# A change to a kernel

A Trainium2 kernel in Tile for eight cores. Each change is traced through the code before it is run; then its result is given, and at the end why.

## The inputs

From the reference program:

~~~python
kernel_name = 'mk_conv_preact_d2_conv_nchw128_r2_6216d5'
~~~

The reference program's inputs, by name, type and shape, before any split over the cores:

~~~text
x: bfloat16 [2, 64, 128, 128]
L0_conv_e0b0c1: bfloat16 [64, 64, 3, 3]
L0_conv_e0b0c2: bfloat16 [64, 64, 3, 3]
L0_conv_e0b1c1: bfloat16 [64, 64, 3, 3]
L0_conv_e0b1c2: bfloat16 [64, 64, 3, 3]
L0_conv_e1b0c1: bfloat16 [64, 64, 3, 3]
L0_conv_e1b0c2: bfloat16 [64, 64, 3, 3]
L0_conv_e1b0ds: bfloat16 [64, 64, 1, 1]
L0_conv_e1b1c1: bfloat16 [64, 64, 3, 3]
L0_conv_e1b1c2: bfloat16 [64, 64, 3, 3]
L0_conv_e2b0c1: bfloat16 [64, 64, 3, 3]
L0_conv_e2b0c2: bfloat16 [64, 64, 3, 3]
L0_conv_e2b0ds: bfloat16 [64, 64, 1, 1]
L0_conv_e2b1c1: bfloat16 [64, 64, 3, 3]
L0_conv_e2b1c2: bfloat16 [64, 64, 3, 3]
L0_conv_dec0w: bfloat16 [64, 64, 2, 2]
L0_conv_dec1w: bfloat16 [64, 64, 2, 2]
L1_conv_w_off: bfloat16 [18, 64, 3, 3]
L1_conv_b_off: bfloat16 [18]
L1_conv_w_def: bfloat16 [64, 64, 3, 3]
~~~

## The kernel

This version passes the check below. Parts that the changes do not touch are left out, as marked.

~~~python
from contextlib import ExitStack
import numpy as np
import concourse.bass as bass
import concourse.tile as tile
from concourse import dve_ops, mybir
from concourse.masks import make_identity
# ... lines 7 to 12 stand in the diff
BN = float(1.0 / np.sqrt(1.0 + 0.001))
# ... lines 14 to 19 stand in the diff
WPAIRS = [("e0b0c1", "e0b0c2"), ("e0b1c1", "e0b1c2"), ("e1b0c1", "e2b0c1"),
          ("e1b0c2", "e1b1c1"), ("e1b1c2", "e2b0c2"), ("e2b1c1", "e2b1c2")]
def input_shard_spec():
    return {"x": ("core_a", None, None, None)}
def kernel(tc, ins, outs):
    ET = mybir.EngineType
    with tc.manual_schedule(engines={ET.PE, ET.Activation, ET.DVE, ET.Pool, ET.SP}), ExitStack() as keep:
        _body(tc, ins, outs, keep)
def _body(tc, ins, outs, keep):
    nc = tc.nc
    x, out = ins["x"], outs[0]
    W = lambda n: ins["L0_conv_" + n]
    V, A, P, T = nc.vector, nc.scalar, nc.gpsimd, nc.tensor
    kp = keep.enter_context(tc.sbuf_pool(name="keep", bufs=1))
    conv_pools = ExitStack()
    cp = conv_pools.enter_context(tc.sbuf_pool(name="const", bufs=1))
    ap = conv_pools.enter_context(tc.sbuf_pool(name="act", bufs=1))
    tp = conv_pools.enter_context(tc.sbuf_pool(name="tmp", bufs=2))
    pT = conv_pools.enter_context(tc.tile_pool(name="psT", bufs=3, space=PS))
    pC = conv_pools.enter_context(tc.tile_pool(name="psC", bufs=4, space=PS))
# ... lines 40 to 43 left out
    def load_pair(a, b, eng):
        t = cp.tile([128, 576], BF, name="wn_" + a)
# ... lines 46 to 48 left out
    load_pair(*WPAIRS[0], A)
    load_pair(*WPAIRS[1], nc.sync)
    b_sp = nc.sync.partition_id() % 4
    pid_v = V.partition_id()
    pid_a = A.partition_id()
    def rows_of(start, n):
        return x[0, :, bass.ds(start, n), :].rearrange("c (i p) w -> p c i w", p=2)
    own = nc.sync.snap(b_sp * 32, min_val=0, max_val=96)
    top = nc.sync.snap((b_sp * 32 + 124) % 128, min_val=0, max_val=124)
    bot = nc.sync.snap((b_sp * 32 + 32) % 128, min_val=0, max_val=124)
    for p in range(2):
        nc.sync.dma_start(out=xr[p * 64:(p + 1) * 64, 2:18, :], in_=rows_of(own, 32)[p])
    load_pair(*WPAIRS[2], A)
# ... lines 62 to 67 left out
    wds = cp.tile([128, 64], BF, name="wds")
    nc.sync.dma_start(out=wds[0:64, :], in_=W("e1b0ds").rearrange("o i a b -> o (i a b)"))
    nc.sync.dma_start(out=wds[64:128, :], in_=W("e2b0ds").rearrange("o i a b -> o (i a b)"))
    wdec = cp.tile([128, 2, 256], BF, name="wdec")
    for n in range(2):
        for h in range(2):
            nc.sync.dma_start(out=wdec[h * 64:(h + 1) * 64, n, :], in_=W("dec%dw" % n).rearrange("c o k l -> c (o k l)"))
    wdefn = cp.tile([64, 576], BF, name="wdefn")
    nc.sync.dma_start(out=wdefn[:], in_=ins["L1_conv_w_def"].rearrange("o i a b -> o (i a b)"))
    woffn = cp.tile([32, 576], BF, name="woffn")
    nc.sync.dma_start(out=woffn[0:18, :], in_=ins["L1_conv_w_off"].rearrange("o i a b -> o (i a b)"))
    Lb = cp.tile([128, 64], BF, name="Lb")
    bo = ins["L1_conv_b_off"].rearrange("(k t) -> t k", t=2)
    ident = kp.tile([128, 128], BF, name="ident")
    mav = cp.tile([128, 128], F32, name="mav")
    smat = cp.tile([32, 2, 32, 2], F32, name="smat")
    L1 = cp.tile([128, 10, 2, 3, 128], BF, name="L1")
    L2 = cp.tile([128, 2, 3, 3, 128], BF, name="L2")
    Loff = cp.tile([128, 2, 3, 64], BF, name="Loff")
    Lds = cp.tile([128, 2, 2, 128], BF, name="Lds")
    Ldec = cp.tile([128, 2, 2, 2, 128], BF, name="Ldec")
    Wp = kp.tile([128, 4, 64], BF, name="Wp")
    W8 = kp.tile([128, 2, 64], BF, name="W8")
    def zero(t, eng=P):
        n = len(t.shape)
        letters = "abcdef"[:n - 1]
        fl = t.rearrange("p %s -> p (%s)" % (" ".join(letters), " ".join(letters))) if n > 2 else t
# ... lines 95 to 106 left out
    P.affine_select(out=smat[:], in_=smat[:], pattern=[[0, 2], [1, 32], [0, 2]],
                    compare_op=ALU.is_equal, fill=0.0, base=0, channel_multiplier=-1)
# ... lines 109 to 118 left out
    V.tensor_add(out=tmpm[:, 0:1], in0=oh[:, 0:1], in1=oh[:, 4:5])
    V.tensor_add(out=tmpm[:, 1:2], in0=oh[:, 3:4], in1=oh[:, 7:8])
    V.memset(mk[:], 1.0)
    for c0, src in ((0, 0), (2, 1)):
        V.tensor_scalar(out=mk[:, c0:c0 + 1], in0=tmpm[:, src:src + 1], scalar1=-1.0, scalar2=1.0, op0=ALU.mult, op1=ALU.add)
    V.tensor_copy(out=mk[0:64, 1:2], in_=mk[0:64, 0:1])
    V.tensor_copy(out=mk[64:128, 3:4], in_=mk[64:128, 2:3])
# ... lines 126 to 128 left out
        V.tensor_scalar(out=t[:], in0=mk[:], scalar1=v, scalar2=None, op0=ALU.mult)
        mkc[nm] = t
    lowm = cp.tile([128, 1], F32, name="lowm")
    V.reduce_sum(out=lowm[:], in_=ident[:].rearrange("p (h j) -> p h j", h=2)[:, :, 18:36], axis=mybir.AxisListType.XY)
    V.tensor_scalar(out=lowm[:], in0=lowm[:], scalar1=-1.0, scalar2=None, op0=ALU.mult)
# ... lines 134 to 140 left out
    def transposed(w, np_, typ):
        ps = pT.tile([128, 3, 128], BF, name="pst")
# ... lines 143 to 149 left out
    def prep_parts(pair):
# ... lines 151 to 164 left out
        def g1(e):
# ... lines 166 to 168 left out
        def g2(e):
# ... lines 170 to 179 left out
    def prep_def(e):
        pdf = pT.tile([128, 9, 64], BF, name="pst")
        vd = wdefn[:].rearrange("p (i t) -> p t i", t=9)
        for k in range(9):
            for h in range(2):
                T.transpose(pdf[h * 64:h * 64 + 64, k, :], vd[:, k, :], ident[0:64, 0:64])
        for h in range(2):
            hp = slice(h * 64, h * 64 + 64)
            for o, i in ((Wp[hp], pdf[hp, h:8:2, :]), (W8[hp, h, :], pdf[hp, 8, :])):
                if e is A:
                    A.activation(o, i, AF.Copy, scale=-1.0)
                else:
                    V.tensor_scalar(out=o, in0=i, scalar1=-1.0, scalar2=None, op0=ALU.mult)
    def prep_off(typ):
        def f(e):
            p = transposed(woffn, 18, typ)
            for rows, a, rout in {0: [(slice(0, 128), 0, 0)], 1: [(slice(0, 128), 1, 1)],
                                  2: [(slice(0, 64), 1, 0), (slice(64, 128), 0, 1)]}[typ]:
                sv_ = p[rows, :, 0:18].rearrange("p x (k t) -> p x t k", t=2)
                for set_ in range(3):
                    ev(e, Loff[rows, a, :, set_ * 18 + rout * 9:set_ * 18 + rout * 9 + 9], sv_[:, :, 1 if set_ < 2 else 0, :])
        return f
    def keep_warm(n):
        pw = pC.tile([128, 512], F32, name="pc")
        for _ in range(n):
            T.matmul(pw[:], L1[:, 0, 0, 0, :], L1[:, 0:2].rearrange("p n a k m -> p (n a k m)")[:, 0:512], start=True, stop=True)
    pm = pM.tile([128, 128], F32, name="pm")
    sm2 = smat[:].rearrange("g a b c -> g (a b c)")
    T.matmul(pm[:], sm2, sm2, start=True, stop=True)
    A.activation(mav[:], pm[:], AF.Copy, scale=1.0 / 16)
    pp = prep_parts(WPAIRS[0])
    pp[0](A), pp[1](V), pp[2](A)
    for f in prep_parts(WPAIRS[1]):
        f(A)
    def to_e2(mv, name):
        V.scalar_tensor_tensor(out=mv[:, 1:2], in0=mv[:, 0:1], scalar=mv[:, 0:1], in1=mv[:, 1:2], op0=ALU.mult, op1=ALU.add)
    img = V.snap((pid_v // 4) * 4, min_val=0, max_val=4)
    def group_stats(slots, off, name):
        sg = cp.tile([128, 4, 2], F32, name=name + "s")
        V.tensor_copy(out=sg[:], in_=slots(bass.ds(img + off if off else img, 4)))
        pm_ = pM.tile([128, 128], F32, name="pm")
        T.matmul(pm_[:, 0:8], mav[:], sg[:].rearrange("p a b -> p (a b)"), start=True, stop=True)
        g = cp.tile([128, 4], F32, name=name)
        V.reduce_sum(out=g[:, 0:2], in_=pm_[:, 0:8].rearrange("p (a b) -> p b a", b=2), axis=mybir.AxisListType.X)
        V.scalar_tensor_tensor(out=g[:, 2:3], in0=g[:, 0:1], scalar=g[:, 0:1], in1=g[:, 1:2], op0=ALU.mult, op1=ALU.subtract)
        V.tensor_scalar(out=g[:, 2:3], in0=g[:, 2:3], scalar1=0.0, scalar2=None, op0=ALU.min)
        A.activation(g[:, 3:4], g[:, 2:3], AF.Sqrt, bias=epst[:], scale=-1.0)
        V.reciprocal(out=g[:, 1:2], in_=g[:, 3:4])
        return g[:, 0:1], g[:, 1:2]
    st = cp.tile([128, 4, 6], F32, name="st")
    for q in range(4):
        V.bn_stats(out=st[:, q, :], in_=xr[:, 2 + 4 * q:6 + 4 * q, :].rearrange("p a b -> p (a b)"))
    mv1 = cp.tile([128, 2], F32, name="mv1")
    V.bn_aggr(out=mv1[:], in_=st[:].rearrange("p a b -> p (a b)"))
    to_e2(mv1, "sq1")
    mva = cp.tile([128, 8, 2], F32, name="mva")
    with tc.collective(replica_groups=GROUPS, shared_outs=[mva[:]], sems=1) as cc:
        (recv,) = cc.sems
        inc = cc.remote_dma_broadcast_einops(mva[:], mv1[:], remote_sem=recv, repeat="R p f -> S p R f")
        cc.wait_inc(recv, inc, acquire=[mva[:]])
    X1 = act_tile(18, 128, "X1")
    H2 = act_tile(17, 128, "H2")
    F0 = act_tile(23, 128, "F0")
    for f in prep_parts(WPAIRS[2]):
        f(A)
    pp3 = prep_parts(WPAIRS[3])
    pp3[0](A)
    keep_warm(5)
    mu1, rstd1 = group_stats(lambda d: mva[:, d, :], 0, "g1")
    rm = cp.tile([128, 2], F32, name="rm")
    for j, c0 in ((0, 0), (1, 2)):
        V.tensor_mul(out=rm[:, j:j + 1], in0=rstd1, in1=mk[:, c0:c0 + 1])
    for lo, hi, sc in ((0, 2, rm[:, 0:1]), (2, 6, rstd1), (6, 12, rstd1), (12, 18, rstd1), (18, 20, rm[:, 1:2])):
        V.tensor_scalar(out=X0[:, lo:hi, 1:129], in0=xr[:, lo:hi, :], scalar1=mu1, scalar2=sc, op0=ALU.subtract, op1=ALU.mult)
# ... lines 254 to 259 stand in the diff
    def halo_bufs(buf, w, name):
        own_n = buf.shape[1] - 7
        src = ap.tile([128, 10, 4, w], BF, name=name + "s")
        dst = ap.tile([128, 10, 4, w], BF, name=name + "d")
        zero(src[:])
        for e in (0, 9):
            zero(dst[:, e])
        return buf, w, own_n, src, dst
    halo0 = halo_bufs(F0, 128, "hx0")
    for n in range(2):
        for rin in range(2):
            h = slice(rin * 64, rin * 64 + 64)
            for l in range(2):
                P.tensor_copy(out=Ldec[h, n, rin, l, :].rearrange("p (k o) -> p k o", k=2),
                              in_=wdec[h, n, :].rearrange("p (o k l) -> p l k o", k=2, l=2)[:, l])
    E1 = [act_tile(n, 64, "E1_%d" % n) for n in (11, 10, 9, 15)]
    halo1 = halo_bufs(E1[3], 64, "hx1")
    E2 = [act_tile(n, 32, "E2_%d" % n) for n in (7, 6, 5, 4)]
# ... lines 278 to 283 stand in the diff
    hs = ap.tile([128, 10, 256], BF, name="hs")
    hd = ap.tile([128, 10, 256], BF, name="hd")
    zero(hs[:])
    for e in (0, 9):
        zero(hd[:, e])
    for set_ in range(3):
        for r in range(2):
            nc.sync.dma_start(out=Lb[0:1, set_ * 18 + r * 9:set_ * 18 + r * 9 + 9], in_=bo[1 if set_ < 2 else 0].unsqueeze(0))
    P.memset(Lb[32:33, 0:36], 1.0)
    kxi = cp.tile([65, 12, 3], I32, name="kxi")
    P.iota(kxi[64:65], pattern=[[0, 12], [1, 3]], base=-1, channel_multiplier=0)
    P.tensor_copy(out=Lb[64:65, 0:36], in_=kxi[64:65].rearrange("p a b -> p (a b)"))
    xo = cp.tile([128, 3, 128], BF, name="xo")
    zero(xo[:])
    P.memset(xo[0:1], 1.0)
    P.memset(xo[64:65], 1.0)
    xi = cp.tile([33, 3, 128], I32, name="xi")
    P.iota(xi[32:33], pattern=[[0, 3], [1, 128]], base=0, channel_multiplier=0)
    P.tensor_copy(out=xo[32:33], in_=xi[32:33])
    negqi = cp.tile([128, 1], I32, name="negqi")
    P.iota(negqi[:], pattern=[[0, 1]], base=0, channel_multiplier=-1)
    negq = kp.tile([128, 1], F32, name="negq")
    P.tensor_copy(out=negq[:], in_=negqi[:])
    sv = cp.tile([128, 2, 18], F32, name="sv")
    for h in range(2):
# ... lines 309 to 318 stand in the diff
        for i, n in groups:
            ps = pC.tile([128, 512], F32, name="pc")
            pv = ps[:, 0:n * w].rearrange("p (a b) -> p a b", a=n)
            lst = mms(i, n)
            for j, (l, r) in enumerate(lst):
                T.matmul(pv, l, r, start=(j == 0), stop=(j == len(lst) - 1))
            ev_fn(i, n, pv)
            for _ in range(fe):
                if fill:
                    fill.pop(0)(V)
    def split(n, g):
        return [(i, min(g, n - i)) for i in range(0, n, g)]
    def mm_s1(ci, src, w):
        return lambda i, n: [(L1[:, ci, a, kx, :], src[:, i + a:i + a + n, kx:kx + w]) for a in range(2) for kx in range(3)]
    def ev_relu(dst, w, scale, masks, off=0):
        key = "bn" if scale == BN else "bn2"
        def f(i0, n, pv):
            j = 0
            while j < n:
                if i0 + j in masks:
                    m = masks[i0 + j]
                    A.activation(dst[:, off + i0 + j, 1:w + 1], pv[:, j, :], AF.Relu, scale=mkc[key][:, m:m + 1])
                    j += 1
                    continue
                k = j
                while k < n and i0 + k not in masks:
                    k += 1
                A.activation(dst[:, off + i0 + j:off + i0 + k, 1:w + 1], pv[:, j:k, :], AF.Relu, scale=scale)
                j = k
        return f
    def ev_res(dst, w, res, roff, masks, off=0):
        def f(i0, n, pv):
            j = 0
            while j < n:
                k = j + 1
                s0 = BIG
                if i0 + j in masks:
                    m = masks[i0 + j]
                    s0 = mkc["big"][:, m:m + 1]
                else:
                    while k < n and i0 + k not in masks:
                        k += 1
                V.custom_op(dve_ops.TENSOR_ADD_SAT, out=dst[:, off + i0 + j:off + i0 + k, 1:w + 1], in0=pv[:, j:k, :],
                                    in1=res[:, i0 + j + roff:i0 + k + roff, 1:w + 1], s0=s0, s1=0.0)
                j = k
        return f
    def halo_send(h):
        buf, w, own_n, src, dst = h
        V.tensor_copy(out=src[:, bass.ds(pid_v + 2, 1), :, :], in_=buf[:, own_n:own_n + 4, 1:w + 1].unsqueeze(1))
        A.activation(src[:, bass.ds(pid_a, 1), 0:3, :], buf[:, 4:7, 1:w + 1].unsqueeze(1), AF.Copy)
        sf = src[:].rearrange("p a b c -> p a (b c)")
        df = dst[:].rearrange("p a b c -> p a (b c)")
        with tc.collective(replica_groups=GROUPS, shared_outs=[df[:, 1:9]], sems=1) as cc:
            (recv,) = cc.sems
            inc = cc.remote_dma_broadcast_einops(df[:, 1:9], sf[:, 1:9], remote_sem=recv, rearrange="R p S f -> S p R f")
            cc.wait_inc(recv, inc, acquire=[df[:, 1:9]])
    def halo_recv(h):
        buf, w, own_n, src, dst = h
        V.tensor_scalar(out=buf[:, 0:4, 1:w + 1].unsqueeze(1), in0=dst[:, bass.ds(pid_v, 1), :, :], scalar1=mk[:, 0:1], scalar2=None, op0=ALU.mult)
        A.activation(buf[:, own_n + 4:own_n + 7, 1:w + 1].unsqueeze(1), dst[:, bass.ds(pid_a + 2, 1), 0:3, :], AF.Copy, scale=mk[:, 2:3])
# ... lines 379 to 382 left out
    c4 = mm_s1(s1i("e0b1c2"), H2, 128), ev_res(F0, 128, X1, 1, {}, off=4)
# ... lines 384 to 386 left out
    fill.pop(0)(A)
    V.scalar_tensor_tensor(out=x2f[:], in0=F0[:, 4:20, 1:129], scalar=BN, in1=xr[:, 2:18, :], op0=ALU.mult, op1=ALU.add)
    def level(net, src, bufs, w, names, ns, halo):
        hb, y1, h2, o = bufs
        n0, n1, n2, n3 = ns
        def mm_s2(i, n):
            return [(L2[:, net, a, kx, :], src[:, 2 * i + a:2 * i + a + 2 * n - 1:2, kx:kx + 2 * w:2]) for a in range(3) for kx in range(3)]
# ... lines 394 to 414 left out
    V.tensor_scalar(out=f1s[:], in0=F1[:, 4:12, 1:65], scalar1=BN * BN2, scalar2=None, op0=ALU.mult)
    level(1, F1, E2, 32, ("e2b0c2", "e2b1c1", "e2b1c2"), (7, 6, 5, 4), halo1)
    Q = E2[3]
# ... lines 418 to 424 left out
        V.tensor_add(out=D0[:, 4 * h:4 * h + 4], in0=t0[:, 4 * h:4 * h + 4], in1=f1s[:, 4 * h:4 * h + 4])
    x2 = kp.tile([128, 16, 128], BF, name="x2")
    sums = cp.tile([128, 2, 4], F32, name="sums")
    sqd = tp.tile([128, 512], BF, name="sqd")
    v2 = lambda t: t.rearrange("p a (b c) -> p a b c", b=2)
    mv2 = cp.tile([128, 2], F32, name="mv2")
    mvb = cp.tile([128, 8, 2], F32, name="mvb")
    with tc.collective(replica_groups=GROUPS, shared_outs=[hd[:, 1:9], mvb[:]], sems=2) as cc:
        rows_sem, stat_sem = cc.sems
        for q in (0, 3, 1, 2):
            pd1 = pC.tile([128, 512], F32, name="pc")
            pv = pd1[:].rearrange("p (j r w l) -> p r l j w", j=2, r=2, w=64)
            for j, (r, l) in enumerate(((0, 0), (0, 1), (1, 0), (1, 1))):
                T.matmul(pv[:, r, l], Ldec[:, 1, r, l, :], D0[:, 2 * q:2 * q + 2, :], start=(j == 0), stop=(j == 3), skip_group_check=True)
            xq = x2[:, 4 * q:4 * q + 4, :]
            V.scalar_tensor_tensor(out=xq, in0=pd1[:].rearrange("p (a b) -> p a b", a=4), scalar=0.0, in1=x2f[:, 4 * q:4 * q + 4, :],
                                   op0=ALU.max, op1=ALU.add, accum_out=sums[:, 0, q:q + 1])
            if q == 3:
                V.tensor_copy(out=v2(hs[:, bass.ds(pid_v, 1), :]), in_=x2[:, 0:2, :].unsqueeze(1))
                V.tensor_copy(out=v2(hs[:, bass.ds(pid_v + 2, 1), :]), in_=x2[:, 14:16, :].unsqueeze(1))
                inc_r = cc.remote_dma_broadcast_einops(hd[:, 1:9], hs[:, 1:9], remote_sem=rows_sem, rearrange="R p S f -> S p R f")
            A.activation(sqd[:], xq.rearrange("p a b -> p (a b)"), AF.Square, accum_out=sums[:, 1, q:q + 1])
        keep_warm(14)
        V.reduce_sum(out=mv2[:], in_=sums[:], axis=mybir.AxisListType.X)
        V.tensor_scalar(out=mv2[:], in0=mv2[:], scalar1=1.0 / 2048, scalar2=None, op0=ALU.mult)
        inc_s = cc.remote_dma_broadcast_einops(mvb[:], mv2[:], remote_sem=stat_sem, repeat="R p f -> S p R f")
        cc.wait_inc(rows_sem, inc_r, acquire=[hd[:, 1:9]])
        cc.wait_inc(stat_sem, inc_s, acquire=[mvb[:]])
    mu2, rstd2 = group_stats(lambda d: mvb[:, d, :], 0, "g2")
    keep_warm(12)
    rm2 = cp.tile([128, 2], F32, name="rm2")
    for j, c0 in ((0, 0), (1, 2)):
        V.tensor_mul(out=rm2[:, j:j + 1], in0=rstd2, in1=mk[:, c0:c0 + 1])
    def norm2(lo, hi):
        V.tensor_scalar(out=X2n[:, lo + 2:hi + 2, 1:129], in0=x2[:, lo:hi, :], scalar1=mu2, scalar2=rstd2, op0=ALU.subtract, op1=ALU.mult)
    V.tensor_scalar(out=X2n[:, 0:2, 1:129].unsqueeze(1), in0=v2(hd[:, bass.ds(pid_v, 1), :]), scalar1=mu2, scalar2=rm2[:, 0:1], op0=ALU.subtract, op1=ALU.mult)
    norm2(0, 12)
    norm2(12, 16)
    V.tensor_scalar(out=X2n[:, 18:20, 1:129].unsqueeze(1), in0=v2(hd[:, bass.ds(pid_v + 2, 1), :]), scalar1=mu2, scalar2=rm2[:, 1:2], op0=ALU.subtract, op1=ALU.mult)
    wpm = kp.tile([128, 2, 9, 128], BF, name="wpm")
    px_eng = [nc.sync, A]
    def offsets(i):
        ps = pC.tile([128, 512], F32, name="pc")
        for h in range(2):
            pv = ps[h * 64:h * 64 + 64, 0:384].rearrange("p (a b) -> p a b", a=3)
            T.matmul(pv, Lb[:], xo[:], start=True, stop=False, skip_group_check=True)
        for j, (a, kx) in enumerate([(a, kx) for a in range(2) for kx in range(3)]):
            for h in range(2):
                pv = ps[h * 64:h * 64 + 64, 0:384].rearrange("p (a b) -> p a b", a=3)
                p0 = i + a + 1 + 8 * h
                T.matmul(pv, Loff[:, a, kx, :], X2n[:, p0:p0 + 3, kx:kx + 128], start=False, stop=(j == 5), skip_group_check=True)
        pv = ps[:, 0:384].rearrange("p (a b) -> p a b", a=3)
        hi = tp.tile([128, 3, 128], BF, name="hi")
        A.activation(hi[:], pv, AF.Copy)
        V.tensor_scalar(out=wpm[:, 0, i:i + 3], in0=hi[:], scalar1=0.0, scalar2=1.0, op0=ALU.max, op1=ALU.min)
        V.tensor_scalar(out=wpm[:, 1, i:i + 3], in0=hi[:], scalar1=0.0, scalar2=-1.0, op0=ALU.min, op1=ALU.max)
        V.scalar_tensor_tensor(out=rt[:, i:i + 3, :], in0=hi[:], scalar=lowm[:], in1=pv, op0=ALU.mult, op1=ALU.add)
    def store_w(c, engs):
        n = 0
        for half in range(2):
            for par in range(2):
                p0 = 2 * c + 1 - par
                r = half * 64 + 36 + par * 9
                engs[n % len(engs)].dma_start(out=wd[c, :, :, par, half, :], in_=wpm[r:r + 9, :, p0:p0 + 2, :].rearrange("k s i x -> k s (i x)"))
                n += 1
    offsets(0)
    store_w(0, [nc.sync, P])
    offsets(3)
    offsets(6)
    conv_pools.close()
    with (
        tc.tile_pool(name="psX", bufs=2, space=PS) as pX,
        tc.tile_pool(name="psS", bufs=3, space=PS) as pS,
        tc.tile_pool(name="psO", bufs=1, space=PS) as pO,
        tc.sbuf_pool(name="du", bufs=4) as du,
        tc.sbuf_pool(name="dB", bufs=7) as dB,
        tc.sbuf_pool(name="do", bufs=2) as do,
        tc.sbuf_pool(name="dw", bufs=1) as dw,
# ... lines 503 to 509 stand in the diff
                nc.sync.dma_start(out=wbs[c][32 * g:32 * g + 1], in_=wd[c, 3 * g:3 * g + 3].rearrange("k s a h x -> k (s a h x)").unsqueeze(0))
        steps = [(c, ks) for c in range(4) for ks in ((0, 1), (2, 3), (4, 5), (6, 7), (8,))]
        taps = [(c, k) for c, ks in steps for k in ks]
# ... lines 513 to 518 stand in the diff
        def pixel_major(j0, n, e):
            px_ = pS.tile([128, 8, 128], BF, name="ps")
# ... lines 521 to 591 stand in the diff
                inc = cc.remote_dma_broadcast_einops(oa[:], ob[:], remote_sem=recv, repeat="R p f -> S p R f")
                cc.wait_inc(recv, inc, acquire=[oa[:]])
            for half in range(2):
# ... lines 595 to 600 stand in the diff
        stage_a()
# ... lines 602 to 618 stand in the diff
~~~

## The check

Each version is built for the chip and then run in the instruction-level simulator with its race detector on. The run must end, and the outputs must be finite and agree with the reference within bounds. A version can fail by a data race, a semaphore race, a deadlock, NaN or inf, wrong values, a read of memory that it has not written, or a refusal by the build. The simulator fills memory that was never written with NaN and refuses most reads of bytes that still belong to an earlier tile. Tile gives a tile its slot at its first write; tiles of one tag take their slots in the order in which the code first writes them, while other ready work may be reordered; a deadlock over slots is found when the kernel is built.

## Change 1, to the kernel above

~~~diff
--- before.py
+++ after.py
@@ -7,6 +7,7 @@
 F32 = mybir.dt.float32
 BF = mybir.dt.bfloat16
 I32 = mybir.dt.int32
+U32 = mybir.dt.uint32
 AF = mybir.ActivationFunctionType
 ALU = mybir.AluOpType
 PS = bass.MemoryType.PSUM
@@ -14,6 +15,7 @@
 BN2 = BN * BN
 BIG = 3.0e38
 GROUPS = [list(range(8))]
+PAD = 136
 NPE = 2
 S1 = ["e0b0c1", "e0b0c2", "e0b1c1", "e0b1c2", "e1b0c2", "e1b1c1", "e1b1c2", "e2b0c2", "e2b1c1", "e2b1c2"]
 S2 = ["e1b0c1", "e2b0c1"]
@@ -254,6 +256,65 @@
     pp3[1](A)
     pp3[2](A)
     keep_warm(4)
+    code = kp.tile([128, 324], F32, name="code")
+    iox = kp.tile([128, 128], BF, name="iox")
+    pair2 = kp.tile([128, 64], BF, name="pair2")
+    pcol = kp.tile([128, 8], F32, name="pcol")
+    zrow = kp.tile([128, 64], BF, name="zrow")
+    ones = kp.tile([128, 1], F32, name="ones")
+    def far_constants():
+        ci = cp.tile([128, 324], I32, name="codei")
+        P.iota(ci[:], pattern=[[1, 324]], base=1, channel_multiplier=324)
+        P.tensor_copy(out=code[:], in_=ci[:])
+        xi2 = cp.tile([128, 128], I32, name="xi2")
+        P.iota(xi2[:], pattern=[[1, 128]], base=0, channel_multiplier=0)
+        P.tensor_copy(out=iox[:], in_=xi2[:])
+        P.tensor_tensor(out=pair2[:], in0=ident[:, 0:64], in1=ident[:, 64:128], op=ALU.add)
+        P.memset(zrow[:], 0.0)
+        P.memset(ones[:], 1.0)
+        col = lambda j: pcol[:, j:j + 1]
+        V.tensor_scalar(out=col(0), in0=negq[:], scalar1=-1.0, scalar2=None, op0=ALU.mult)
+        V.tensor_scalar(out=col(1), in0=col(0), scalar1=64.0, scalar2=None, op0=ALU.is_ge)
+        V.scalar_tensor_tensor(out=col(2), in0=col(1), scalar=-64.0, in1=col(0), op0=ALU.mult, op1=ALU.add)
+        V.tensor_scalar(out=col(2), in0=col(2), scalar1=36.0, scalar2=None, op0=ALU.subtract)
+        V.tensor_scalar(out=col(3), in0=col(2), scalar1=9.0, scalar2=None, op0=ALU.is_ge)
+        V.scalar_tensor_tensor(out=col(4), in0=col(3), scalar=-9.0, in1=col(2), op0=ALU.mult, op1=ALU.add)
+        V.tensor_scalar(out=col(5), in0=col(4), scalar1=3.0, scalar2=None, op0=ALU.is_ge)
+        V.scalar_tensor_tensor(out=col(5), in0=col(4), scalar=6.0, in1=col(5), op0=ALU.is_ge, op1=ALU.add)
+        V.reduce_sum(out=col(6), in_=ident[:].rearrange("p (g i) -> p g i", i=8)[:, :, 7:8], axis=mybir.AxisListType.XY)
+        dcon = cp.tile([128, 9, 24], F32, name="dcon")
+        dcb = cp.tile([128, 9, 24], BF, name="dcb")
+        tab = cp.tile([128, 2, 72], F32, name="dtabc")
+        P.memset(dcon[:], 0.0)
+        ip = cp.tile([128, 9], I32, name="ip")
+        P.iota(ip[:], pattern=[[2, 9]], base=2, channel_multiplier=0)
+        ipf = cp.tile([128, 9], F32, name="ipf")
+        P.tensor_copy(out=ipf[:], in_=ip[:])
+        off = cp.tile([128, 1], F32, name="roff")
+        V.scalar_tensor_tensor(out=off[:], in0=col(1), scalar=16.0, in1=col(3), op0=ALU.mult, op1=ALU.add)
+        V.tensor_add(out=off[:], in0=off[:], in1=col(5))
+        V.tensor_scalar(out=dcon[:, :, 0], in0=ipf[:], scalar1=off[:], scalar2=None, op0=ALU.add)
+        V.tensor_scalar(out=dcon[:, :, 1:10], in0=iox[:, 0:9].unsqueeze(1).to_broadcast([128, 9, 9]), scalar1=col(4), scalar2=None, op0=ALU.is_equal)
+        P.memset(tab[:], 0.0)
+        for a in (0, 4):
+            P.memset(tab[:, 1, a:a + 28:9], 1.0)
+            P.memset(tab[:, 0, 4 + a:4 + a + 28:9], 1.0)
+        yv = lambda par, i, p0: tab[:, par, 36:72].rearrange("p (a b) -> p a b", b=4)[:, p0:p0 + 7:2, i:i + 1]
+        for par, i, p0 in ((1, 0, 0), (1, 2, 1), (0, 1, 1), (0, 3, 2)):
+            P.memset(yv(par, i, p0), 1.0)
+        dif = cp.tile([128, 72], F32, name="dtabd")
+        V.tensor_sub(out=dif[:], in0=tab[:, 1], in1=tab[:, 0])
+        V.scalar_tensor_tensor(out=tab[:, 1], in0=dif[:], scalar=col(3), in1=tab[:, 0], op0=ALU.mult, op1=ALU.add)
+        chv = dcon[:, :, 10:18].rearrange("p a (c h) -> p a c h", h=2)
+        cv = tab[:, 1, 0:36].rearrange("p (a b) -> p a b", b=4)
+        V.tensor_scalar(out=chv[:, :, :, 1], in0=cv, scalar1=col(1), scalar2=None, op0=ALU.mult)
+        V.tensor_sub(out=chv[:, :, :, 0], in0=cv, in1=chv[:, :, :, 1])
+        V.tensor_copy(out=dcon[:, :, 18:22], in_=tab[:, 1, 36:72].rearrange("p (a b) -> p a b", b=4))
+        V.tensor_copy(out=dcb[:], in_=dcon[:])
+        for h in range(2):
+            nc.sync.dma_start(out=rtab[h, :, :, 384:408], in_=dcb[64 * h + 36:64 * h + 54])
+        nc.sync.dma_start(out=dtab[0], in_=zrow[0:39, :])
+        nc.sync.dma_start(out=dtab[129:131].rearrange("a b c -> (a b) c"), in_=zrow[0:78, :])
     zero(L1[:, 6:8])
     for t in (Lds, L1[:, 8:10], W8, Ldec, Loff, Lb):
         zero(t[:])
@@ -278,6 +339,14 @@
     X2n = act_tile(20, 128, "X2n", kp)
     D0 = ap.tile([128, 8, 64], BF, name="D0")
     rt = kp.tile([128, 9, 128], BF, name="rt")
+    rtab = nc.dram_tensor("rtab", [2, 18, 9, 408], BF)
+    dyd = nc.dram_tensor("dyd", [2, 18 * 9 * 128], BF)
+    dtab = nc.dram_tensor("dtab", [131, 39, 64], BF)
+    keyd = nc.dram_tensor("keyd", [1024], F32)
+    slotd = nc.dram_tensor("slotd", [64], F32)
+    xd = nc.dram_tensor("xd", [128 * 2048], BF)
+    xg = nc.dram_tensor("xg", [8 * 128 * 2048], BF)
+    xp = nc.dram_tensor("xp", [128, PAD + 128 + PAD, 64], BF)
     wd = nc.dram_tensor("wd", [4, 9, 2, 2, 2, 256], BF)
     XT = kp.tile([128, 40, 64], BF, name="XT")
     DT = kp.tile([128, 40, 64], BF, name="DT")
@@ -309,10 +378,9 @@
         P.tensor_tensor(out=sv[:, h], in0=ident[:, h * 64:h * 64 + 18], in1=ident[:, h * 64 + 18:h * 64 + 36], op=ALU.add)
     sel = kp.tile([128, 2, 18, 64], BF, name="sel")
     P.tensor_copy(out=sel[:], in_=sv[:].unsqueeze(3).to_broadcast([128, 2, 18, 64]))
-    selw = kp.tile([128, 2, 2, NPE, 64], BF, name="selw")
-    for par in range(2):
-        sw = ident[:].rearrange("p (h j) -> p h j", h=2)[:, :, 36 + par * 9:36 + par * 9 + NPE]
-        P.tensor_copy(out=selw[:, :, par], in_=sw.unsqueeze(3).to_broadcast([128, 2, NPE, 64]))
+    selw = kp.tile([128, 2, 18, 64], BF, name="selw")
+    P.tensor_copy(out=selw[:], in_=ident[:].rearrange("p (h j) -> p h j", h=2)[:, :, 36:54].unsqueeze(3).to_broadcast([128, 2, 18, 64]))
+    far_constants()
     fill = []
     fill += [prep_ds] + prep_parts(WPAIRS[4]) + prep_parts(WPAIRS[5]) + [prep_off(0), prep_off(1), prep_off(2), prep_def]
     def conv(groups, w, mms, ev_fn, fe=0):
@@ -502,90 +570,108 @@
         tc.sbuf_pool(name="dw", bufs=1) as dw,
     ):
         wbs = []
-        for c in range(4):
+        for c in range(2):
             wb = dw.tile([65, 3, 2048], BF, name="wb%d" % c)
             wbs.append(wb)
         def load_w(c):
             for g in range(3):
-                nc.sync.dma_start(out=wbs[c][32 * g:32 * g + 1], in_=wd[c, 3 * g:3 * g + 3].rearrange("k s a h x -> k (s a h x)").unsqueeze(0))
+                nc.sync.dma_start(out=wbs[c % 2][32 * g:32 * g + 1], in_=wd[c, 3 * g:3 * g + 3].rearrange("k s a h x -> k (s a h x)").unsqueeze(0))
         steps = [(c, ks) for c in range(4) for ks in ((0, 1), (2, 3), (4, 5), (6, 7), (8,))]
         taps = [(c, k) for c, ks in steps for k in ks]
         Bs, Ss = {}, {}
         state = {"a": 0, "po": None}
         load_w(0)
+        dyf = dw.tile([128, 324], BF, name="dyf")
+        for h in range(2):
+            nc.sync.dma_start(out=dyd[h].rearrange("(r x) -> r x", r=18), in_=rt[64 * h + 36:64 * h + 54].rearrange("r a x -> r (a x)"))
+        nc.sync.dma_start(out=dyf[:], in_=dyd[:, :].rearrange("h (p f) -> (h p) f", p=64))
+        for h in range(2):
+            for j in range(3):
+                nc.sync.dma_start(out=rtab[h, :, :, j * 128:j * 128 + 128], in_=rt[64 * h + 18 * j:64 * h + 18 * j + 18])
         for c in range(1, 4):
             store_w(c, [nc.sync])
-            load_w(c)
+        load_w(1)
         def pixel_major(j0, n, e):
             px_ = pS.tile([128, 8, 128], BF, name="ps")
             for j in range(n):
                 T.transpose(px_[:, j, :], X2n[:, j0 + j, 1:129], ident[:])
             ev(e, XT[:, 2 * j0:2 * j0 + 2 * n, :], px_[:, 0:n, :].rearrange("p a (b c) -> p (a b) c", b=2))
+        def pe_rows(c, k, lhs, src):
+            t = pX.tile([128, 2, 512], F32, name="px")
+            for par in range(2):
+                p0 = 2 * c + 1 - par
+                for half in range(2):
+                    for mh in range(2):
+                        o_ap = t[mh * 64:mh * 64 + 64, par, half * 256:half * 256 + 256].rearrange("p (i x) -> p i x", i=2)
+                        T.matmul(o_ap, lhs[:, half, par * 9 + k, :], src[:, p0:p0 + 2, :], start=(half == 0), stop=(half == 1), skip_group_check=True)
+            return t[:].rearrange("p a b -> p (a b)")
+        def hat(c, k, tt, B):
+            A.activation(tt[:], pe_rows(c, k, sel, rt), AF.Abs, bias=negq[:])
+            V.tensor_scalar(out=B[:, 0, :], in0=tt[:], scalar1=1.0, scalar2=1.0, op0=ALU.min, op1=ALU.subtract)
+        def pe_weights(c, k, B, w):
+            for sg in range(2):
+                V.tensor_tensor(out=B[:, 1 + sg, :], in0=pe_rows(c, k, selw, w[:, sg]), in1=B[:, 0, :], op=ALU.mult)
         def stage_a():
             if state["a"] >= len(taps):
                 return
             c, k = taps[state["a"]]
             state["a"] += 1
-            px = pX.tile([128, 2, 512], F32, name="px")
-            for par in range(2):
-                p0 = 2 * c + 1 - par
-                for half in range(2):
-                    for mh in range(2):
-                        o_ap = px[mh * 64:mh * 64 + 64, par, half * 256:half * 256 + 256].rearrange("p (i x) -> p i x", i=2)
-                        T.matmul(o_ap, sel[:, half, par * 9 + k, :], rt[:, p0:p0 + 2, :], start=(half == 0), stop=(half == 1), skip_group_check=True)
             tt = du.tile([128, 1024], BF, name="tt")
-            A.activation(tt[:], px[:].rearrange("p a b -> p (a b)"), AF.Abs, bias=negq[:])
             B = dB.tile([128, 3, 1024], BF, name="B")
-            V.tensor_scalar(out=B[:, 0, :], in0=tt[:], scalar1=1.0, scalar2=1.0, op0=ALU.min, op1=ALU.subtract)
+            hat(c, k, tt, B)
             if c == 0 and k < NPE:
-                for sg in range(2):
-                    wt = pX.tile([128, 2, 512], F32, name="px")
-                    for par in range(2):
-                        p0 = 2 * c + 1 - par
-                        for half in range(2):
-                            for mh in range(2):
-                                o_ap = wt[mh * 64:mh * 64 + 64, par, half * 256:half * 256 + 256].rearrange("p (i x) -> p i x", i=2)
-                                T.matmul(o_ap, selw[:, half, par, k, :], wpm[:, sg, p0:p0 + 2, :], start=(half == 0), stop=(half == 1), skip_group_check=True)
-                    V.tensor_tensor(out=B[:, 1 + sg, :], in0=wt[:].rearrange("p a b -> p (a b)"), in1=B[:, 0, :], op=ALU.mult)
+                pe_weights(c, k, B, wpm)
             else:
                 wbc = du.tile([128, 2, 1024], BF, name="wbc")
-                P.partition_broadcast(wbc[:].rearrange("p a b -> p (a b)"), wbs[c][32 * (k // 3):32 * (k // 3) + 1, k % 3, :])
+                P.partition_broadcast(wbc[:].rearrange("p a b -> p (a b)"), wbs[c % 2][32 * (k // 3):32 * (k // 3) + 1, k % 3, :])
                 V.tensor_tensor(out=B[:, 1:3, :], in0=wbc[:], in1=B[:, 0:1, :].to_broadcast([128, 2, 1024]), op=ALU.mult)
             Bs[c, k] = B
-        def samples(c, cols):
+        def samples(c, cols, tiles, Bs, S=None):
             ps = pS.tile([128, 512], F32, name="ps")
             for yy in range(4):
                 base = (1 - yy % 2) * 512 + (yy // 2) * 128
-                for j in range(3):
+                for n, (j, rows, sh) in enumerate(tiles):
                     for m, (k, half) in enumerate(cols):
-                        r = 4 * c + yy + 16 * half + k // 3 - 1 + 4
-                        lw = (XT[:, r], DT[:, r], DT[:, r - 1])[j]
-                        T.matmul(ps[m * 64:m * 64 + 64, yy * 128:(yy + 1) * 128], lw, Bs[c, k][:, j, base + half * 256:base + half * 256 + 128],
-                                 start=(yy == 0 and j == 0), stop=(yy == 3 and j == 2), skip_group_check=True)
-            S = du.tile([128, 512], BF, name="S")
+                        r = 4 * c + yy + 16 * half + k // 3 - 1 + 4 + sh
+                        T.matmul(ps[m * 64:m * 64 + 64, yy * 128:(yy + 1) * 128], rows[:, r], Bs[c, k][:, j, base + half * 256:base + half * 256 + 128],
+                                 start=(yy == 0 and n == 0), stop=(yy == 3 and n == len(tiles) - 1), skip_group_check=True)
+            S = S or du.tile([128, 512], BF, name="S")
             A.activation(S[:], ps[:], AF.Copy)
             return S
+        near = [(0, XT, 0), (1, DT, 0), (2, DT, -1)]
+        def weigh(po, ks, S, first, last=False):
+            for half in range(2):
+                o = po[half * 64:half * 64 + 64, :]
+                if len(ks) == 2:
+                    T.matmul(o, Wp[:, ks[0] // 2, :], S[half][:], start=first, stop=last, skip_group_check=True)
+                else:
+                    T.matmul(o, W8[:, half, :], S[0][:], start=first, stop=last, skip_group_check=True)
         def stage_w(v):
             c, ks = steps[v]
             if ks[0] == 0:
                 state["po"] = pO.tile([128, 512], F32, name="po")
             po = state["po"]
-            for half in range(2):
-                o = po[half * 64:half * 64 + 64, :]
-                if len(ks) == 2:
-                    T.matmul(o, Wp[:, ks[0] // 2, :], Ss[v][half][:], start=(ks[0] == 0), stop=False, skip_group_check=True)
+            weigh(po, ks, Ss[v], ks[0] == 0)
+            if len(ks) == 1:
+                if c == 0:
+                    A.activation(acc0[:], po[:], AF.Copy)
                 else:
-                    T.matmul(o, W8[:, half, :], Ss[v][0][:], start=False, stop=False, skip_group_check=True)
-            if len(ks) == 1:
-                finish_chunk(c, po)
+                    finish_chunk(c, po)
         def finish_chunk(c, po):
+            first = po is None
+            if first:
+                po = pS.tile([128, 512], F32, name="ps")
             for half in range(2):
                 for par in range(2):
                     pov = po[half * 64:half * 64 + 64, :].rearrange("p (i e x) -> p e i x", i=2, e=2)[:, par]
                     T.matmul(pov, ident[:, par * 64:par * 64 + 64], x2[:, 2 * c + 8 * half:2 * c + 8 * half + 2, :],
-                             start=False, stop=(par == 1), skip_group_check=True)
+                             start=(first and par == 0), stop=False, skip_group_check=True)
+            T.matmul(po[:], farl[:, c].rearrange("s h o -> s (h o)"), farr[:].rearrange("s y x -> s (y x)"), start=False, stop=True, skip_group_check=True)
             ob = do.tile([128, 512], BF, name="ob")
-            A.activation(ob[:], po[:], AF.Copy)
+            if first:
+                V.tensor_add(out=ob[:], in0=po[:], in1=acc0[:])
+            else:
+                A.activation(ob[:], po[:], AF.Copy)
             oa = do.tile([128, 8, 512], BF, name="oa")
             with tc.collective(replica_groups=GROUPS, shared_outs=[oa[:]], sems=1) as cc:
                 (recv,) = cc.sems
@@ -595,6 +681,165 @@
                 for im in range(2):
                     dst = out[im].rearrange("o (b h c r) w -> h c o b (r w)", b=4, h=2, c=4)[half, c]
                     nc.sync.dma_start(out=dst, in_=oa[half * 64:half * 64 + 64, im * 4:im * 4 + 4, :])
+        acc0 = dw.tile([128, 512], F32, name="acc0")
+        farl = dw.tile([64, 4, 2, 64], BF, name="farl")
+        farr = dw.tile([64, 4, 128], BF, name="farr")
+        fs = dw.tile([128, 24], F32, name="fs")
+        fi = dw.tile([128, 8], I32, name="fi")
+        flag = dw.tile([1, 1], I32, name="flag")
+        f = lambda j: fs[:, j:j + 1]
+        g1 = dw.tile([128, 408], BF, name="g1")
+        g2 = dw.tile([128, 64], BF, name="g2")
+        eqx = dw.tile([128, 128], BF, name="eqx")
+        CODE, X, PX, TF, GT, Q, DD, DY, E, R, F1_, LO, HI = range(13)
+        def far_keys():
+            ab = dw.tile([128, 324], BF, name="ab")
+            key = dw.tile([128, 324], F32, name="key")
+            k8 = dw.tile([128, 8], F32, name="k8")
+            V.scalar_tensor_tensor(out=ab[:], in0=dyf[:], scalar=-1.0, in1=dyf[:], op0=ALU.mult, op1=ALU.max)
+            V.scalar_tensor_tensor(out=key[:], in0=ab[:], scalar=1.0, in1=code[:], op0=ALU.is_gt, op1=ALU.mult)
+            V.max(out=k8[:], in_=key[:])
+            nc.sync.dma_start(out=keyd[:].rearrange("(p i) -> p i", p=128), in_=k8[:])
+        kg = dw.tile([8, 128], F32, name="kg")
+        def far_group_load():
+            nc.sync.dma_start(out=kg[:], in_=keyd[:].rearrange("(g i) -> g i", g=8))
+        def far_groups():
+            s8 = dw.tile([8, 8], F32, name="s8")
+            V.max(out=s8[:], in_=kg[:])
+            nc.sync.dma_start(out=slotd[:].rearrange("(g i) -> g i", g=8), in_=s8[:])
+            for j in range(2):
+                nc.sync.dma_start(out=f(CODE)[64 * j:64 * j + 64], in_=slotd[:].unsqueeze(1))
+        def far_decode():
+            V.tensor_scalar(out=fi[:, 0:1], in0=f(CODE), scalar1=1.0, scalar2=0.0, op0=ALU.subtract, op1=ALU.max)
+            V.tensor_scalar(out=fi[:, 1:2], in0=fi[:, 0:1], scalar1=7, scalar2=None, op0=ALU.arith_shift_right)
+            V.tensor_scalar(out=fi[:, 2:3], in0=fi[:, 0:1], scalar1=127, scalar2=None, op0=ALU.bitwise_and)
+            V.tensor_copy(out=f(X), in_=fi[:, 2:3])
+            V.tensor_scalar(out=eqx[:], in0=iox[:], scalar1=f(X), scalar2=None, op0=ALU.is_equal)
+        def far_gather1():
+            P.indirect_dma_start(g1[:], None, rtab[:, :, :, :].rearrange("a b c d -> (a b c) d"), bass.IndirectOffsetOnAxis(ap=fi[:, 1:2], axis=0))
+        def far_weights():
+            jk = dw.tile([128, 128], BF, name="jk")
+            for j, o in ((0, HI), (1, LO), (2, DY)):
+                V.scalar_tensor_tensor(out=jk[:], in0=g1[:, j * 128:j * 128 + 128], scalar=1.0, in1=eqx[:], op0=ALU.mult, op1=ALU.mult, accum_out=f(o))
+            V.scalar_tensor_tensor(out=f(PX), in0=f(HI), scalar=1.0, in1=f(LO), op0=ALU.add, op1=ALU.add)
+            V.tensor_scalar(out=f(PX), in0=f(PX), scalar1=0.0, scalar2=129.0, op0=ALU.max, op1=ALU.min)
+            V.tensor_copy(out=fi[:, 3:4], in_=f(PX))
+            V.tensor_copy(out=f(TF), in_=fi[:, 3:4])
+            V.tensor_tensor(out=f(GT), in0=f(TF), in1=f(PX), op=ALU.is_gt)
+            V.scalar_tensor_tensor(out=f(Q), in0=f(TF), scalar=pcol[:, 1:2], in1=f(GT), op0=ALU.add, op1=ALU.subtract)
+            V.tensor_scalar(out=f(DD), in0=f(DY), scalar1=-1.0, scalar2=1.0, op0=ALU.max, op1=ALU.min)
+            V.tensor_sub(out=f(E), in0=f(DY), in1=f(DD))
+            V.tensor_scalar(out=f(E), in0=f(E), scalar1=-1.0, scalar2=1.0, op0=ALU.max, op1=ALU.min)
+            V.tensor_scalar(out=f(R), in0=f(E), scalar1=0.0, scalar2=3.0, op0=ALU.is_gt, op1=ALU.mult)
+            V.scalar_tensor_tensor(out=f(R), in0=f(R), scalar=-2.0, in1=g1[:, 384:385], op0=ALU.add, op1=ALU.add)
+            V.scalar_tensor_tensor(out=f(R), in0=f(Q), scalar=39.0, in1=f(R), op0=ALU.mult, op1=ALU.add)
+            V.tensor_copy(out=fi[:, 4:5], in_=f(R))
+            V.tensor_sub(out=f(DD), in0=f(PX), in1=f(Q))
+            V.scalar_tensor_tensor(out=f(DD), in0=f(DD), scalar=-1.0, in1=f(DD), op0=ALU.mult, op1=ALU.max)
+            V.tensor_scalar(out=f(DD), in0=f(DD), scalar1=1.0, scalar2=1.0, op0=ALU.min, op1=ALU.subtract)
+            V.tensor_mul(out=f(E), in0=f(E), in1=f(DD))
+            V.scalar_tensor_tensor(out=f(F1_), in0=f(DY), scalar=-1.0, in1=f(DY), op0=ALU.mult, op1=ALU.max)
+            V.tensor_scalar(out=f(F1_), in0=f(F1_), scalar1=2.0, scalar2=0.0, op0=ALU.subtract, op1=ALU.max)
+            V.scalar_tensor_tensor(out=f(F1_), in0=f(CODE), scalar=pcol[:, 6:7], in1=f(F1_), op0=ALU.mult, op1=ALU.add)
+        def far_gather2():
+            P.indirect_dma_start(g2[:], None, dtab[:, :, :].rearrange("a b c -> (a b) c"), bass.IndirectOffsetOnAxis(ap=fi[:, 4:5], axis=0))
+        def far_values():
+            vx = dw.tile([128, 9, 64], BF, name="vx")
+            V.scalar_tensor_tensor(out=vx[:], in0=g2[:].unsqueeze(1).to_broadcast([128, 9, 64]), scalar=f(E),
+                                   in1=g1[:, 385:394].unsqueeze(2).to_broadcast([128, 9, 64]), op0=ALU.mult, op1=ALU.mult)
+            V.tensor_tensor(out=farr[:], in0=eqx[0:64].unsqueeze(1).to_broadcast([64, 4, 128]),
+                            in1=g1[0:64, 402:406].unsqueeze(2).to_broadcast([64, 4, 128]), op=ALU.mult)
+            return vx
+        def far_project(vx):
+            pt = pS.tile([128, 512], F32, name="ps")
+            vxf = vx[:].rearrange("p k c -> p (k c)")
+            for i in range(5):
+                m = 128 if i < 4 else 64
+                T.matmul(pt[0:m, i * 64:i * 64 + 64], vxf[:, i * 128:i * 128 + m], pair2[:], start=(i == 0), stop=(i == 4), skip_group_check=True)
+            T.matmul(pt[0:1, 511:512], f(F1_), ones[:], start=False, stop=True, skip_group_check=True)
+            vt = dw.tile([128, 5, 64], BF, name="vt")
+            A.activation(vt[:, 0:4].rearrange("p a b -> p (a b)"), pt[:, 0:256], AF.Copy)
+            A.activation(vt[0:64, 4], pt[0:64, 256:320], AF.Copy)
+            V.tensor_scalar(out=flag[:], in0=pt[0:1, 511:512], scalar1=0.0, scalar2=None, op0=ALU.is_gt)
+            return vt
+        def far_out(vt):
+            pt = pS.tile([128, 512], F32, name="ps")
+            for i in range(4):
+                T.matmul(pt[0:64, 0:64], vt[:, i, :], Wp[:, i, :], start=(i == 0), stop=False, skip_group_check=True)
+            T.matmul(pt[0:64, 0:64], vt[0:64, 4, :], W8[0:64, 0, :], start=False, stop=True, skip_group_check=True)
+            V.tensor_tensor(out=farl[:].rearrange("s c h o -> s (c h) o"), in0=pt[0:64, 0:64].unsqueeze(1).to_broadcast([64, 8, 64]),
+                            in1=g1[0:64, 394:402].unsqueeze(2).to_broadcast([64, 8, 64]), op=ALU.mult)
+        def share_rows():
+            nc.sync.dma_start(out=xd[:].rearrange("(p f) -> p f", p=128), in_=XT[:, 4:36].rearrange("p a b -> p (a b)"))
+            with tc.collective(replica_groups=GROUPS, shared_outs=[xg[:]], sems=1) as cc:
+                (recv,) = cc.sems
+                inc = cc.remote_dma_broadcast_einops(xg[:], xd[:], remote_sem=recv, repeat="R c -> S (R c)")
+                cc.wait_inc(recv, inc, acquire=[xg[:]])
+        def general_loop():
+            fl = nc.values_load(flag[0:1, 0:1], min_val=0, max_val=1)
+            with tc.If(fl > 0):
+                V.memset(farl[:], 0.0)
+                img_s = nc.sync.snap((nc.sync.partition_id() // 4) * 4, min_val=0, max_val=4)
+                for r in range(4):
+                    xgv = xg[:].rearrange("(r p f) -> r p f", r=8, p=128)
+                    nc.sync.dma_start(out=xp[:, PAD + 32 * r:PAD + 32 * r + 32, :].rearrange("p a b -> p (a b)").unsqueeze(0), in_=xgv[bass.ds(img_s + r, 1)])
+                for r in (0, PAD + 128):
+                    nc.sync.dma_start(out=xp[:, r:r + PAD, :], in_=zrow[:].unsqueeze(1).to_broadcast([128, PAD, 64]))
+                mx = dw.tile([128, 4], F32, name="mx")
+                V.tensor_reduce(out=mx[:, 0:1], in_=dyf[:], op=ALU.max, axis=mybir.AxisListType.X, apply_absolute_value=True)
+                idf = dw.tile([128, 128], F32, name="idf")
+                V.tensor_scalar(out=idf[:], in0=ident[:], scalar1=mx[:, 0:1], scalar2=None, op0=ALU.mult)
+                onesq = dw.tile([128, 1], F32, name="onesq")
+                V.memset(onesq[:], 1.0)
+                pt = pS.tile([128, 512], F32, name="ps")
+                T.matmul(pt[0:1, 0:128], onesq[:], idf[:], start=True, stop=True)
+                V.tensor_reduce(out=mx[0:1, 1:2], in_=pt[0:1, 0:128], op=ALU.max, axis=mybir.AxisListType.X)
+                ji = dw.tile([1, 1], I32, name="ji")
+                V.tensor_scalar(out=ji[:], in0=mx[0:1, 1:2], scalar1=1.0, scalar2=131.0, op0=ALU.add, op1=ALU.min)
+                jt = dw.tile([128, 1], F32, name="jt")
+                V.memset(jt[:], 0.0)
+                fb = dw.tile([128, 4, 512], F32, name="fb")
+                V.memset(fb[:], 0.0)
+                wj = dw.tile([128, 2, 9, 128], BF, name="wj")
+                xw = dw.tile([128, 40, 64], BF, name="xw")
+                dj = dw.tile([128, 2, 39, 64], BF, name="dj")
+                tj = dw.tile([128, 1024], BF, name="tj")
+                Bf = [dw.tile([128, 3, 1024], BF, name=n) for n in ("Bf0", "Bf1")]
+                Sf = [dw.tile([128, 512], BF, name=n) for n in ("Sf0", "Sf1")]
+                nj = nc.values_load(ji[0:1, 0:1], min_val=1, max_val=132)
+                with tc.For_i(1, nj, 1) as j:
+                    V.tensor_scalar(out=jt[:], in0=jt[:], scalar1=1.0, scalar2=None, op0=ALU.add)
+                    V.tensor_scalar(out=wj[:, 0], in0=rt[:], scalar1=jt[:], scalar2=0.0, op0=ALU.subtract, op1=ALU.max)
+                    V.tensor_scalar(out=wj[:, 0], in0=wj[:, 0], scalar1=1.0, scalar2=None, op0=ALU.min)
+                    V.tensor_scalar(out=wj[:, 1], in0=rt[:], scalar1=jt[:], scalar2=0.0, op0=ALU.add, op1=ALU.min)
+                    V.tensor_scalar(out=wj[:, 1], in0=wj[:, 1], scalar1=-1.0, scalar2=None, op0=ALU.max)
+                    for sg in range(2):
+                        r0 = nc.sync.snap((nc.sync.partition_id() % 4) * 32 + (PAD - 4) + (j if sg == 0 else 0 - j), min_val=0, max_val=2 * PAD + 128 - 40)
+                        nc.sync.dma_start(out=xw[:], in_=xp[:, bass.ds(r0, 40), :])
+                        V.tensor_sub(out=dj[:, sg], in0=xw[:, 1:40, :], in1=xw[:, 0:39, :])
+                    for c in range(4):
+                        Bj = {}
+                        far = [(1, dj[:, 0], 0), (2, dj[:, 1], -1)]
+                        for cc_, ks in steps[5 * c:5 * c + 5]:
+                            for k in ks:
+                                Bj[c, k] = Bf[k % 2]
+                                hat(c, k, tj, Bj[c, k])
+                                pe_weights(c, k, Bj[c, k], wj)
+                            if len(ks) == 2:
+                                S = [samples(c, [(ks[0], h), (ks[1], h)], far, Bj, Sf[h]) for h in range(2)]
+                            else:
+                                S = [samples(c, [(8, 0), (8, 1)], far, Bj, Sf[0])]
+                            po = pS.tile([128, 512], F32, name="ps")
+                            weigh(po, ks, S, True, True)
+                            V.tensor_add(out=fb[:, c], in0=fb[:, c], in1=po[:])
+                fbb = dj[:].rearrange("p s r c -> p (s r c)")[:, 0:2048].rearrange("p (c x) -> p c x", c=4)
+                V.tensor_copy(out=fbb, in_=fb[:])
+                xc = wj[:].rearrange("p s a x -> p (s a) x")[:, 0:16]
+                for h in range(2):
+                    for e in range(2):
+                        nc.sync.dma_start(out=xc[64 * e:64 * e + 64, 8 * h:8 * h + 8, :],
+                                          in_=fbb[64 * h:64 * h + 64].rearrange("p c (i e x) -> p e (c i) x", i=2, e=2)[:, e])
+                V.tensor_add(out=x2[:], in0=x2[:], in1=xc)
         stage_a()
         pixel_major(0, 8, A)
         pixel_major(8, 8, V)
@@ -602,17 +847,44 @@
         pixel_major(16, 4, A)
         for r0, r1 in ((0, 11), (11, 27), (27, 39)):
             V.tensor_sub(out=DT[:, r0:r1, :], in0=XT[:, r0 + 1:r1 + 1, :], in1=XT[:, r0:r1, :])
+        nc.sync.dma_start(out=dtab[1:129].rearrange("q a b -> q (a b)"), in_=DT[:, 0:39].rearrange("p a b -> p (a b)"))
         stage_a()
         stage_a()
+        far_state = {}
+        def far_step(v):
+            if v == 0:
+                far_keys()
+                far_group_load()
+            elif v == 2:
+                far_groups()
+                share_rows()
+            elif v == 3:
+                far_decode()
+            elif v == 4:
+                load_w(2)
+                far_gather1()
+            elif v == 5:
+                far_weights()
+            elif v == 6:
+                far_gather2()
+            elif v == 7:
+                far_state["v"] = far_project(far_values())
+            elif v == 8:
+                far_out(far_state["v"])
+            elif v == 9:
+                general_loop()
+                finish_chunk(0, None)
+                load_w(3)
         for v, (c, ks) in enumerate(steps):
             stage_a()
             if len(ks) == 2:
-                s0 = samples(c, [(ks[0], 0), (ks[1], 0)])
+                s0 = samples(c, [(ks[0], 0), (ks[1], 0)], near, Bs)
                 stage_a()
-                s1 = samples(c, [(ks[0], 1), (ks[1], 1)])
+                s1 = samples(c, [(ks[0], 1), (ks[1], 1)], near, Bs)
                 Ss[v] = (s0, s1)
             else:
-                Ss[v] = (samples(c, [(ks[0], 0), (ks[0], 1)]),)
+                Ss[v] = (samples(c, [(ks[0], 0), (ks[0], 1)], near, Bs),)
             if v:
                 stage_w(v - 1)
+            far_step(v)
         stage_w(len(steps) - 1)
~~~

### Trace

1. The diff, in order.
- Constants: `U32` (unused) and `PAD = 136`.
- `far_constants`: tiles in `kp` and `cp`, iotas, first writes to `rtab[..., 384:408]`, `dtab[0]`, `dtab[129:131]`.
- Eight DRAM tensors: `rtab`, `dyd`, `dtab`, `keyd`, `slotd`, `xd`, `xg`, `xp`.
- `selw` grows to [128, 2, 18, 64].
- `wbs` goes from four tiles to two, indexed `c % 2`; `load_w(2)` and `load_w(3)` move into the step loop.
- `stage_a`, `samples` and `stage_w` are refactored; chunk 0 parks in `acc0` and finishes at step 9.
- A far path of 64 slots, `share_rows`, a conditional `general_loop`, `far_step`.

2. Names and constants. `far_constants()` is called after `selw`, hence after `rtab`, `dtab` and `negq` exist. `code` = 324p+f+1, at most 41472, exact in fp32. `dyd[h]` holds 18·9·128 = 20736 = 64·324, so `dyf` uses the same flat index. Index >> 7 is (h, r, a), 324 rows as in `rtab`; index & 127 is x. Consistent.

3. Do the tables cover their indices? `a:a+28:9` gives four entries. For parity 0 they are 4,13,22,31 and 8,17,26,35, rows 2c+1 and 2c+2; for parity 1 rows 2c and 2c+1. These match `p0 = 2*c + 1 - par`. `yv` reaches p0+6 = 8 at most, inside 9. The row base is 2+2a+16h+par+k//3; parity 1, a=2c+i, yy=2i gives 4c+yy+3+k//3+16h, as in `samples`. The largest is 37.

4. Empty slots decode `max(CODE-1,0)` = 0. Could element 0, if far, be counted many times? It is h=0, parity 0, a=0, and parity 0 has no entry in row 0. Its `g1[394:402]` is zero, so its `farl` row is zero. Harmless.

5. Gather bounds. PX is held to 0..129, Q is floor plus 0 or 1, at most 130; R = 39Q + base + 1 or −2. The base is 2..37, giving 0..38 within a row, and the top is 5108 < 131·39 = 5109. All of `dtab` is written: row 0, rows 1–128 from `DT[:, 0:39]`, rows 129–130 from 78 rows of `zrow`. `rtab` columns 0–383 come from three `rt` slices per half and 384–407 from `dcb`. No unwritten byte is gathered. The Trainium skill's page on DMA says one queue does not order dependent DMAs; a completion wait must. These go through named DRAM tensors like `wd`, whose store and reload rely on Tile's tracked dependencies; the new accesses are written as APs of those tensors, so the same tracking applies.

6. Signs. `B[:, 0]` is min(|·|,1)−1, negative, and `Wp` is negated. E is multiplied by the negative DD, so `vx` is negative and times `Wp` positive. E>0 picks D[r+1], E<0 picks D[r−2], one beyond the near taps r and r−1. Agrees.

7. `wb` reuse. The printed lines show three `stage_a` calls before the loop, with perhaps one in the omitted line. Each five-step chunk adds nine, so by the end of v=4 at least 12 taps are issued, and those of c=0 that read `wb0` are all among them. `load_w(2)` follows. With three early calls, 18 are issued through v=7 and tap 18 (c=2) comes at v=8. By v=9 at least 21 are issued, past tap 17, so `load_w(3)` may replace `wb1`; tap 27 comes later. Writer and readers are in the right order.

8. PSUM. `psX` takes four banks, `psS` three, `psO` one: eight. In `finish_chunk(0, None)` each half starts in its own quadrants; par=1 fills other columns with clear bits, and the far matmul adds over all 128 partitions. In `far_project`, i=0 clears all four quadrants and i=1..4 and column 511 overwrite. The copies read columns 0–255, partitions 0–63 of 256–319, and one cell at 511, all written. Rows 64–127 of `vt[:, 4]` are never read. By the Trainium skill's page on PSUM, `first_mm` clears bits in the bank for the written quadrants, which this relies on correctly.

9. Late SBUF, in bytes padded to 32. `kp` visible: 38624. `du`: 7168·4 = 28672. `dB`: 6144·7 = 43008. `do`: 9216·2 = 18432. `dw`: two `wb` 24576; far path through `vt` 10752; `mx`, `idf`, `onesq`, `ji`, `jt` 640; `fb` 8192; `wj` 4608; `xw` 5120; `dj` 9984; `tj` 2048; `Bf` 12288; `Sf` 2048; total 80256. The sum is 208992. The Trainium skill's SBUF page gives about 208 KiB usable, leaving about 3,800. Only an unprinted `kp` tile could upset that.

10. Slots and order. `S` keeps four buffers: `Ss[v-1]` is consumed after two new tiles, as before. `ps` tiles are each read soon after being filled. Pool's gather at v=4 waits for `fi` from v=3; Vector's `far_weights` at v=5 waits for that gather; nothing earlier on Pool waits for it. `po` is copied to `acc0` before chunk 1 writes `pO`. No cycle appears.

11. `general_loop`. Could cores disagree on the flag and hang? No collective is inside the `If`; `share_rows` precedes it on every core. r0 lies between 132−131 = 1 and 96+132+131 = 359, within the stated 360; 40 rows end at 399 of 400. `nj` is at least ceil(max), so enough trips run. `Bf[k % 2]` separates each pair. `farl` is zeroed, so far points are not counted twice; `x2` takes the correction at (64e+o, 8h+2c+i), the layout the identity matmul reads.

12. Legality. Pool never touches PSUM. `jk` is bf16 but `accum_out` is fp32, like `sqd`. Shift and mask work on int32. Partitions 36 and 18 are starts for DMA only. `xd`→`xg` broadcasts DRAM to DRAM; sizes match at 8·262144. Whether the builder accepts this form the printed lines cannot settle.

13. Weighing. No certain fault was found. The riskiest new access is the gather from `dtab` with computed rows, closed by the clamp to 0..129 and the zero rows at both ends. Residual risk lies in the DRAM broadcast, the dynamic loop, and the 4 KiB of space. The forecast is a pass.

Verdict before the run: it passes the check (chance of passing: 72 in 100).

### Result

The version passed the check.

## Why change 1 passed

A near version deadlocked:

~~~text
concourse.bass_interp.DeadlockException: Deadlock detected!
Tile B_2335 (needed by I-2257, BassTileConditionalBlock from kernel.py::781) is waiting for a slot of tag 'B' (without tag= or offset=, a tile's tag is its name) of pool 'dB' (bufs=7); only 4 of that tag's slots are held (by B_2055, B_2114, B_2157, B_2209), but this control-flow block can't start until as many are free as its body uses.
If the tiles on a line above must be live at the same time, raise bufs= for their tag or give some of them another tag.
Core 0, ins I-4250, InstMatmult from kernel.py::669 deadlocked waiting for instruction I-4248, InstTensorTensor from kernel.py::840 to complete in instruction I-4250
[cut]
~~~

From that version to this one (the hunks that bear on the fault; 8 others are left out):

~~~diff
--- before.py
+++ after.py
@@ -621,13 +617,15 @@
             c, k = taps[state["a"]]
             state["a"] += 1
-            B = hat(c, k)
+            tt = du.tile([128, 1024], BF, name="tt")
+            B = dB.tile([128, 3, 1024], BF, name="B")
+            hat(c, k, tt, B)
             if c == 0 and k < NPE:
                 pe_weights(c, k, B, wpm)
             else:
                 wbc = du.tile([128, 2, 1024], BF, name="wbc")
-                P.partition_broadcast(wbc[:].rearrange("p a b -> p (a b)"), wbs[c][32 * (k // 3):32 * (k // 3) + 1, k % 3, :])
+                P.partition_broadcast(wbc[:].rearrange("p a b -> p (a b)"), wbs[c % 2][32 * (k // 3):32 * (k // 3) + 1, k % 3, :])
                 V.tensor_tensor(out=B[:, 1:3, :], in0=wbc[:], in1=B[:, 0:1, :].to_broadcast([128, 2, 1024]), op=ALU.mult)
             Bs[c, k] = B
-        def samples(c, cols, tiles, Bs):
+        def samples(c, cols, tiles, Bs, S=None):
             ps = pS.tile([128, 512], F32, name="ps")
             for yy in range(4):
@@ -638,15 +636,15 @@
                         T.matmul(ps[m * 64:m * 64 + 64, yy * 128:(yy + 1) * 128], rows[:, r], Bs[c, k][:, j, base + half * 256:base + half * 256 + 128],
                                  start=(yy == 0 and n == 0), stop=(yy == 3 and n == len(tiles) - 1), skip_group_check=True)
-            S = du.tile([128, 512], BF, name="S")
+            S = S or du.tile([128, 512], BF, name="S")
             A.activation(S[:], ps[:], AF.Copy)
             return S
         near = [(0, XT, 0), (1, DT, 0), (2, DT, -1)]
-        def weigh(po, ks, S, last=False):
+        def weigh(po, ks, S, first, last=False):
             for half in range(2):
                 o = po[half * 64:half * 64 + 64, :]
                 if len(ks) == 2:
-                    T.matmul(o, Wp[:, ks[0] // 2, :], S[half][:], start=(ks[0] == 0), stop=False, skip_group_check=True)
+                    T.matmul(o, Wp[:, ks[0] // 2, :], S[half][:], start=first, stop=last, skip_group_check=True)
                 else:
-                    T.matmul(o, W8[:, half, :], S[0][:], start=False, stop=last, skip_group_check=True)
+                    T.matmul(o, W8[:, half, :], S[0][:], start=first, stop=last, skip_group_check=True)
         def stage_w(v):
             c, ks = steps[v]
@@ -654,5 +652,5 @@
                 state["po"] = pO.tile([128, 512], F32, name="po")
             po = state["po"]
-            weigh(po, ks, Ss[v])
+            weigh(po, ks, Ss[v], ks[0] == 0)
             if len(ks) == 1:
                 if c == 0:
@@ -860,4 +862,5 @@
                 far_decode()
             elif v == 4:
+                load_w(2)
                 far_gather1()
             elif v == 5:
@@ -872,4 +875,5 @@
                 general_loop()
                 finish_chunk(0, None)
+                load_w(3)
         for v, (c, ks) in enumerate(steps):
             stage_a()
~~~

The riskiest place is the conditional block in `general_loop`, issued at v = 9 while the near path holds its rotating tiles. By the message, such a block "can't start until as many are free as its body uses".

In the near version, `hat` itself made `tt` and `B`, so the block's body drew on tag `B` of `dB` (bufs=7), shared with taps prefetched for later chunks. Four slots were held, and the block still could not start. The held tiles are likely chunk 2's prefetched taps, whose readers come after the block in the code; the message's matmul then waits on a Vector `tensor_tensor` that did not complete. It does not name the whole cycle.

Here the block takes nothing from `dB` or `du`: `hat(c, k, tj, Bj[c, k])` writes `Bf = [dw.tile([128, 3, 1024], BF, name=n) for n in ("Bf0", "Bf1")]`, and `samples` gets `Sf[h]`. These names have their own slots in `dw`. The block's accumulators are `ps` tiles, each added into `fb` soon after it is filled. `dj` has its own tile in `dw`, apart from `wbs[0]`, which is reloaded for chunk 2.

The run ended with values within bounds. Whether it took the `If` arm is not shown.

On a chip. No chip run of this version is shown, and a pass in the simulator leaves that open.

The trace in hindsight. The forecast was right. Step 10 decided it, but only in part: it checked `S`, `ps`, `po` and Pool, then said "No cycle appears", without testing whether the conditional block needs slots of `dB` or `du`. Step 11 tested the arm for collectives, bounds and `Bf` reuse, not for slots at entry.

Step 7 miscounted the early calls: the line it took as omitted is printed in the kernel, a `stage_a()` between the markers for lines 595 to 600 and 602 to 618, so there are four. Recounted with four: 4 + 9 = 13 taps by the end of v=4, 19 through v=7, so tap 18 comes at v=7 and not at v=8, and 22 by the end of v=9. Tap 27, c=3's first, is issued at v=12, after `load_w(3)`, so the step's conclusion holds.

The result settles the space doubt of step 9 and the builder's acceptance of the broadcast in step 12.

To carry over. When a Tile conditional block is added amid prefetched tiles, count the slots its body takes from each shared tag against those held by tiles whose readers come after it; dedicated tiles avoid that demand.
